# Shared-expert output for token tiles 8 to 11: gated residual add moved from the vector engine to the scalar engine and GpSimd

A Trainium2 kernel in raw Bass, reviewed for correctness before it was run.

## The reference

~~~python
import numpy as np
import jax
import jax.numpy as jnp
def _softmax(x, axis=-1):
    return jax.nn.softmax(x, axis=axis)
def _gelu(x):
    return jax.nn.gelu(x, approximate=True)
def _silu(x):
    return jax.nn.silu(x)
def _sigmoid(x):
    return jax.nn.sigmoid(x)
def _layernorm(x, axis=-1, eps=1e-05):
    m = jnp.mean(x, axis=axis, keepdims=True)
    v = jnp.var(x, axis=axis, keepdims=True)
    return (x - m) / jnp.sqrt(v + eps)
def _scatter_add(tgt, idx, src, axis=0):
    return tgt.at[idx].add(src)
def _segment_sum(src, seg, n):
    return jax.ops.segment_sum(src, seg, n)
kernel_name = 'mk_flamingo_gated_d1_seqx_r4_713eea'
def setup_inputs(seed: int=0):
    np.random.seed(seed)
    _w = jnp.asarray
    def _rec_inputs():
        import jax
        import jax.numpy as jnp
        _rk = jax.random.key(seed)
        x = 7.22e-05 + 1 * jax.random.normal(jax.random.fold_in(_rk, 1), (16, 128, 256), jnp.float32)
        _lenS = 128 - jax.random.randint(jax.random.fold_in(_rk, 7), (16,), 0, max(1, 128 // 4) + 1, jnp.int32)
        _lenS2 = 128 - jax.random.randint(jax.random.fold_in(_rk, 8), (16,), 0, max(1, 128 // 4) + 1, jnp.int32)
        _ctx_1024P = jax.random.normal(jax.random.fold_in(_rk, 11), (16, 16, 256), jnp.float32)
        _ctx_1024c = jax.random.dirichlet(jax.random.fold_in(_rk, 511), 0.3 * jnp.ones((16,), jnp.float32), (16, 128))
        _ctx_1024t = jnp.einsum('bsk,bkd->bsd', _ctx_1024c, _ctx_1024P)
        _ctx_1024t = _ctx_1024t * jax.lax.rsqrt(jnp.mean(jnp.square(_ctx_1024t)) + 1e-12) * 0.953939
        ctx_1024 = -1.39393e-06 + 0.999914 * (_ctx_1024t + 0.3 * jax.random.normal(jax.random.fold_in(_rk, 611), (16, 128, 256), jnp.float32))
        _g = jax.random.normal(jax.random.fold_in(_rk, 9001), (2, 1), jnp.float32)
        _g = jnp.sign(_g) * jnp.maximum(jnp.abs(_g), 1.0) + (_g == 0) * 1.0
        g_xattn = _g[0]
        g_ffn = _g[1]
        return (x, ctx_1024, g_xattn, g_ffn)
    x, ctx_1024, g_xattn, g_ffn = _rec_inputs()
    def _L0_xattn_setup():
        import jax, jax.numpy as jnp
        import numpy as np
        DIM = 256
        CTX_DIM = 256
        HEADS = 16
        DIM_HEAD = 64
        INNER = HEADS * DIM_HEAD
        FF_INNER = 4 * DIM
        EPS = 1e-05
        def layer_norm(x, g, b):
            mu = jnp.mean(x, axis=-1, keepdims=True)
            var = jnp.var(x, axis=-1, keepdims=True)
            return (x - mu) * jax.lax.rsqrt(var + EPS) * g + b
        key = jax.random.key(seed)
        ks = jax.random.split(key, 9)
        b, n, j = (4, 512, 256)
        inp = {'x': jax.random.normal(ks[0], (b, n, DIM), dtype=jnp.float32), 'context': jax.random.normal(ks[1], (b, j, CTX_DIM), dtype=jnp.float32), 'ln_g': jnp.ones((DIM,), jnp.float32), 'ln_b': jnp.zeros((DIM,), jnp.float32), 'cln_g': jnp.ones((CTX_DIM,), jnp.float32), 'cln_b': jnp.zeros((CTX_DIM,), jnp.float32), 'Wq': jax.random.normal(ks[2], (DIM, INNER), dtype=jnp.float32) * DIM ** (-0.5), 'Wkv': jax.random.normal(ks[3], (CTX_DIM, 2 * DIM_HEAD), dtype=jnp.float32) * CTX_DIM ** (-0.5), 'Wo': jax.random.normal(ks[4], (INNER, DIM), dtype=jnp.float32) * INNER ** (-0.5), 'Wff1': jax.random.normal(ks[5], (DIM, 2 * FF_INNER), dtype=jnp.float32) * DIM ** (-0.5), 'Wff2': jax.random.normal(ks[6], (FF_INNER, DIM), dtype=jnp.float32) * FF_INNER ** (-0.5)}
        return inp
    _L0_xattn_all = _L0_xattn_setup()
    _L0_xattn_in = {k: v for k, v in _L0_xattn_all.items() if k in ('ln_g', 'ln_b', 'cln_g', 'cln_b', 'Wq', 'Wkv', 'Wo', 'Wff1', 'Wff2')}
    del _L0_xattn_all
    def _L0_ffn_setup():
        import jax, jax.numpy as jnp
        import numpy as np
        D_MODEL = 256
        HIDDEN = 256
        NUM_EXPERTS = 8
        TOP_K = 2
        key = jax.random.key(seed)
        ks = jax.random.split(key, 10)
        s = 0.02
        return {'x': jax.random.normal(ks[0], (2, 512, D_MODEL), dtype=jnp.float32), 'gate_w': jax.random.normal(ks[1], (NUM_EXPERTS, D_MODEL), dtype=jnp.float32) * s, 'up_w': jax.random.normal(ks[2], (NUM_EXPERTS, D_MODEL, HIDDEN), dtype=jnp.float32) * s, 'up_b': jnp.zeros((NUM_EXPERTS, HIDDEN), dtype=jnp.float32), 'down_w': jax.random.normal(ks[3], (NUM_EXPERTS, HIDDEN, D_MODEL), dtype=jnp.float32) * s, 'down_b': jnp.zeros((NUM_EXPERTS, D_MODEL), dtype=jnp.float32), 'sh_up_w': jax.random.normal(ks[4], (D_MODEL, HIDDEN), dtype=jnp.float32) * s, 'sh_up_b': jnp.zeros((HIDDEN,), dtype=jnp.float32), 'sh_down_w': jax.random.normal(ks[5], (HIDDEN, D_MODEL), dtype=jnp.float32) * s, 'sh_down_b': jnp.zeros((D_MODEL,), dtype=jnp.float32)}
    _L0_ffn_all = _L0_ffn_setup()
    _L0_ffn_in = {k: v for k, v in _L0_ffn_all.items() if k in ('gate_w', 'up_w', 'up_b', 'down_w', 'down_b', 'sh_up_w', 'sh_up_b', 'sh_down_w', 'sh_down_b')}
    del _L0_ffn_all
    return {'x': x, 'ctx_1024': ctx_1024, 'g_xattn': g_xattn, 'g_ffn': g_ffn, 'L0_xattn_ln_g': _L0_xattn_in['ln_g'], 'L0_xattn_ln_b': _L0_xattn_in['ln_b'], 'L0_xattn_cln_g': _L0_xattn_in['cln_g'], 'L0_xattn_cln_b': _L0_xattn_in['cln_b'], 'L0_xattn_Wq': _L0_xattn_in['Wq'], 'L0_xattn_Wkv': _L0_xattn_in['Wkv'], 'L0_xattn_Wo': _L0_xattn_in['Wo'], 'L0_xattn_Wff1': _L0_xattn_in['Wff1'], 'L0_xattn_Wff2': _L0_xattn_in['Wff2'], 'L0_ffn_gate_w': _L0_ffn_in['gate_w'], 'L0_ffn_up_w': _L0_ffn_in['up_w'], 'L0_ffn_up_b': _L0_ffn_in['up_b'], 'L0_ffn_down_w': _L0_ffn_in['down_w'], 'L0_ffn_down_b': _L0_ffn_in['down_b'], 'L0_ffn_sh_up_w': _L0_ffn_in['sh_up_w'], 'L0_ffn_sh_up_b': _L0_ffn_in['sh_up_b'], 'L0_ffn_sh_down_w': _L0_ffn_in['sh_down_w'], 'L0_ffn_sh_down_b': _L0_ffn_in['sh_down_b']}
def reference(x, ctx_1024, g_xattn, g_ffn, L0_xattn_ln_g, L0_xattn_ln_b, L0_xattn_cln_g, L0_xattn_cln_b, L0_xattn_Wq, L0_xattn_Wkv, L0_xattn_Wo, L0_xattn_Wff1, L0_xattn_Wff2, L0_ffn_gate_w, L0_ffn_up_w, L0_ffn_up_b, L0_ffn_down_w, L0_ffn_down_b, L0_ffn_sh_up_w, L0_ffn_sh_up_b, L0_ffn_sh_down_w, L0_ffn_sh_down_b):
    import jax
    import jax.numpy as jnp
    def _L0_xattn_ref(x, context, ln_g, ln_b, cln_g, cln_b, Wq, Wkv, Wo, Wff1, Wff2):
        import jax, jax.numpy as jnp
        import numpy as np
        DIM = 256
        CTX_DIM = 256
        HEADS = 16
        DIM_HEAD = 64
        INNER = HEADS * DIM_HEAD
        FF_INNER = 4 * DIM
        EPS = 1e-05
        def layer_norm(x, g, b):
            mu = jnp.mean(x, axis=-1, keepdims=True)
            var = jnp.var(x, axis=-1, keepdims=True)
            return (x - mu) * jax.lax.rsqrt(var + EPS) * g + b
        scale = DIM_HEAD ** (-0.5)
        xn = layer_norm(x, ln_g, ln_b)
        cn = layer_norm(context, cln_g, cln_b)
        b, n, _ = xn.shape
        q = (xn @ Wq).reshape(b, n, HEADS, DIM_HEAD).transpose(0, 2, 1, 3) * scale
        kv = cn @ Wkv
        k, v = (kv[..., :DIM_HEAD], kv[..., DIM_HEAD:])
        sim = jnp.einsum('bhid,bjd->bhij', q, k)
        attn = jax.nn.softmax(sim, axis=-1)
        out = jnp.einsum('bhij,bjd->bhid', attn, v)
        out = out.transpose(0, 2, 1, 3).reshape(b, n, INNER) @ Wo
        ff = xn @ Wff1
        h, gate = (ff[..., :FF_INNER], ff[..., FF_INNER:])
        out = out + jax.nn.silu(gate) * h @ Wff2
        return out
    def _L0_ffn_ref(x, gate_w, up_w, up_b, down_w, down_b, sh_up_w, sh_up_b, sh_down_w, sh_down_b):
        import jax, jax.numpy as jnp
        import numpy as np
        D_MODEL = 256
        HIDDEN = 256
        NUM_EXPERTS = 8
        TOP_K = 2
        b, s, d = x.shape
        xf = x.reshape(-1, d)
        shared = jax.nn.silu(x @ sh_up_w + sh_up_b) @ sh_down_w + sh_down_b
        logits = xf @ gate_w.T
        scores = jax.nn.softmax(logits, axis=-1)
        topk_w, topk_i = jax.lax.top_k(scores, TOP_K)
        topk_w = topk_w / (topk_w.sum(axis=-1, keepdims=True) + 1e-20)
        comb = (jax.nn.one_hot(topk_i, NUM_EXPERTS, dtype=xf.dtype) * topk_w[..., None]).sum(axis=1)
        h = jnp.einsum('nd,edh->neh', xf, up_w) + up_b
        h = jax.nn.silu(h)
        ye = jnp.einsum('neh,ehd->ned', h, down_w) + down_b
        y = jnp.einsum('ned,ne->nd', ye, comb).reshape(b, s, d)
        return y + shared
    x = x + jnp.tanh(g_xattn[0]) * _L0_xattn_ref(_layernorm(x, axis=-1), ctx_1024, L0_xattn_ln_g, L0_xattn_ln_b, L0_xattn_cln_g, L0_xattn_cln_b, L0_xattn_Wq, L0_xattn_Wkv, L0_xattn_Wo, L0_xattn_Wff1, L0_xattn_Wff2)
    x = x + jnp.tanh(g_ffn[0]) * _L0_ffn_ref(_layernorm(x, axis=-1), L0_ffn_gate_w, L0_ffn_up_w, L0_ffn_up_b, L0_ffn_down_w, L0_ffn_down_b, L0_ffn_sh_up_w, L0_ffn_sh_up_b, L0_ffn_sh_down_w, L0_ffn_sh_down_b)
    return x
_drawn_inputs = setup_inputs
def setup_inputs(seed=0):
    import zlib
    import numpy as np
    out = dict(_drawn_inputs(seed))
    spreads = {'L0_xattn_ln_g': (1.0, 0.2),
     'L0_xattn_ln_b': (0.0, 0.1),
     'L0_xattn_cln_g': (1.0, 0.2),
     'L0_xattn_cln_b': (0.0, 0.1),
     'L0_ffn_up_b': (0.0, 0.8),
     'L0_ffn_down_b': (0.0, 0.1),
     'L0_ffn_sh_up_b': (0.0, 0.602),
     'L0_ffn_sh_down_b': (0.0, 0.1)}
    factors = {}
    for name, (base, spread) in spreads.items():
        noise = np.random.default_rng([zlib.crc32(name.encode()), seed]).standard_normal(out[name].shape)
        drawn = base * np.exp(spread * noise) if base else spread * noise
        out[name] = jnp.asarray(drawn.astype(out[name].dtype))
    for name, factor in factors.items():
        out[name] = (out[name] * factor).astype(out[name].dtype)
    return out
~~~

## The kernel before

This version passed the check below.

Parts that the change does not touch are left out, as marked.

~~~python
from contextlib import ExitStack
import numpy as np
import concourse.bass as bass
from concourse import mybir
F32 = mybir.dt.float32
F32R = mybir.dt.float32r
I32 = mybir.dt.int32
ALU = mybir.AluOpType
ACT = mybir.ActivationFunctionType
AX = mybir.AxisListType
P = 128
NB, D = 16, 256
H, DH = 16, 64
FF = 1024
NE, HID = 8, 256
KT = D // P
NG = NB // 2
GT = 2 * P
NU = 8
NFF = FF // P
EPS = 1e-5
NEWTON = 3
LN_STEPS = 8 + 3 * NEWTON
RSQRT_GUESS = 0x5F3759DF
WO_T = H * DH // P
NEXT = ["K", "V", "QP0", "QP1"]
MIX_PRO = ["TXx", "TXc", "QP0", "QP1", "K", "V"]
MIX_MID = ["FF0", "QP2", "FF1", "FF2", "QP3", "FF3", "FF4", "X1T", "FF5", "GL", "TXc", "FF6", "FF7",
           "TXx"] + NEXT
MIX_FIRST = [n for n in MIX_MID if n not in ("X1T", "GL")]
MIX_LAST = [n for n in MIX_MID if n not in ["TXc", "TXx"] + NEXT] + ["RK"]
# ... lines 32 to 44 left out
CHUNKS_A = ["wkv", "wq0", "wq1", "ff1_0", "ff2_0", "wo_0", "ff1_1", "ff1_2", "ff2_1", "wo_1", "ff1_3"]
EARLY = 6
CHUNK_SLOT = {0: [6], 1: [7], 2: [8], 3: [9], 4: [10]}
LO_ON_POOL = (2, 4, 5, 6, 7, 8, 9, 10)
NSTAGE = 4
NCA = len(CHUNKS_A)
NPOS = 3
PARK_FROM = 2
PARK_STEPS = (2, 4, 5, 7)
STEPS = 4
ST = 4 * P
TPS = ST // P
TILES = 2 * NB + NE - 1
WINDOW = 4
NWIN = (TILES + 1) // WINDOW
SHIFT = 3
assert (TILES - 3) % WINDOW == 0
NTOK = NB * P
REGION = NTOK + P
PAD_ROW = NE * REGION
NPAD = NE - 1
IDLE_ROW = PAD_ROW + NPAD * P
ROW = D + 2 * NE
AHEAD = 2 * GT + P
NTAB = 44
WIN_TILES = 2 * WINDOW
ROUTE_STEPS = 11
EARLY_GROUPS, LATE_GROUPS = 3, 5
USE_X1T, USE_GL = 0, 1
USE_DOWN = [2, 4, 6, 8]
NUSE = 10
RING = 8
def program(nc, x, ctx_in, g_xattn, g_ffn, ln_g, ln_b, cln_g, cln_b, Wq, Wkv, Wo, Wff1, Wff2,
            gate_w, up_w, up_b, down_w, down_b, sh_up_w, sh_up_b, sh_down_w, sh_down_b, out):
    stack = ExitStack()
    with stack:
        def sb(name, shape, dt=F32):
            return stack.enter_context(nc.sbuf_tensor(name, shape, dt))
        def sem(name):
            return stack.enter_context(nc.semaphore(name))
# ... lines 85 to 100 left out
        NROW = 5 + NE
# ... lines 102 to 179 left out
        tile_row = consts[:, 273:274].bitcast(I32)
        this_tile, tile_before = consts[:, 274:275], consts[:, 275:276]
        window_tiles = consts[:, 276:276 + WIN_TILES]
        turns = consts[:, 284:286].bitcast(I32)
        turn_f = consts[:, 286:288]
        tile_sum, window_f = consts[:, 288:289], consts[:, 289:290]
        past, far = consts[:, 290:298], consts[:, 298:306]
        upto = consts[:, 306:306 + NE * NE].rearrange("p (e f) -> p e f", e=NE)
        floor = consts[:, 370:386].rearrange("p (k e) -> p k e", k=2)
        margin = consts[:, 386:410].rearrange("p (k e) -> p k e", k=3)
        opens = consts[:, 410:426].rearrange("p (k e) -> p k e", k=2)
        due = consts[:, 426:450].rearrange("p (k e) -> p k e", k=3)
        tile_past = consts[:, 450:458]
        start_at = consts[0:1, 478:478 + NE].bitcast(I32)
        shares = consts[:, 486:486 + WIN_TILES]
        late_early = consts[:, 494:494 + 2 * NE].rearrange("p (k e) -> p k e", k=2)
        late, early = [late_early[:, k, :] for k in range(2)]
        meta = th[:, 0:2 * TILES].rearrange("p (t n) -> p t n", n=2)
        flat_ct = ct.rearrange("p a n -> p (a n)")
        upto_n = flat_ct[:, 64:64 + NE * NE].rearrange("p (e f) -> p e f", e=NE)
        window_cmp = flat_ct[:, 128:128 + WIN_TILES * (NE - 1)].rearrange("p (k e) -> p k e", k=WIN_TILES)
        window_e = flat_ct[:, 192:192 + WIN_TILES]
        count_i, count_t = slots8[:, 0, 0, :], slots8[:, 0, 1, :]
        ends, ntiles = slots8[:, 1, 0, :], slots8[:, 1, 1, :]
        xg = kz
        hs = ct
        hsT = [wkv, odd_h]
        pad_pairs = [flat_ct[:, 2 * NE * i:2 * NE * (i + 1)].rearrange("p (e k) -> p e k", k=2) for i in range(3)]
        ys = norm_probs.rearrange("p a n -> p (a n)")
        hh = q_t.rearrange("p a m n -> p (a m n)").rearrange("p (s a m n) -> p s a m n", s=2, a=2, m=KT)
        hf = norm_probs.rearrange("p s (m n) -> p s m n", m=KT)
        slot_rows = nc.dram_tensor("slot_rows", (IDLE_ROW + 4 * P, ROW), F32).ap()
        parked = nc.dram_tensor("parked", (NE - PARK_FROM, P, 4, KT * HID), F32).ap()
        bias_copy = nc.dram_tensor("bias_copy", (2, NE, D), F32).ap()
        out_rows = out.rearrange("b p d -> (b p) d")
        bank = [stack.enter_context(nc.psum_tensor(f"bank{i}", [P, 512], F32)) for i in range(8)]
        sc_ps, t_ps, pv_ps, out_ps, mix_ps = bank[0:2], bank[2], bank[3], bank[4], bank[5:8]
        attended = pv_ps[:, 0:GT].rearrange("p (m n) -> p m n", m=2)
        up_ps, dn_ps = bank[0:4], [*bank[5:8], bank[4]]
        rows_in = sem("rows_in")
        gates_loaded = sem("gates_loaded")
        down_rows_in = sem("down_rows_in")
        down_sums_done = sem("down_sums_done")
        down_sums_stored = sem("down_sums_stored")
        x_in = [sem(f"x_in{g}") for g in range(NG)]
        ctx_loaded = sem("ctx_loaded")
        stage_full = [sem(f"stage_full{i}") for i in range(NSTAGE)]
        kv_hi_done = sem("kv_hi_done")
        chunk_hi_done = sem("chunk_hi_done")
        chunk_split_done = [sem(f"chunk_split_done{n}") for n in range(NCA)]
        ring_hi_done = sem("ring_hi_done")
        ring_ready = sem("ring_ready")
        park_hi = sem("park_hi")
        park_lo = sem("park_lo")
        park_stored = sem("park_stored")
        weights_in = sem("weights_in")
        ident_done = sem("ident_done")
        sort_consts = sem("sort_consts")
        zeros_done = sem("zeros_done")
        cols_filled = sem("cols_filled")
        cols_done = sem("cols_done")
# ... lines 241 to 285 left out
        routed = sem("routed")
        starts_done = sem("starts_done")
        pad_done = sem("pad_done")
        pads_stored = sem("pads_stored")
        table_step = sem("table_step")
        bias_stored = sem("bias_stored")
        bias_in = sem("bias_in")
        tile_biased = sem("tile_biased")
        down_biased = sem("down_biased")
        tables_done = sem("tables_done")
        shares_done = sem("shares_done")
        turns_done = sem("turns_done")
        gathered = [sem(f"gathered{i}") for i in range(4)]
        gT_filled = sem("gT_filled")
        xgh_done = sem("xgh_done")
        xg_ready = sem("xg_ready")
        meta_ready = sem("meta_ready")
        tile_up_filled = sem("tile_up_filled")
        tile_silu_done = sem("tile_silu_done")
        hT_filled = sem("hT_filled")
        hTh_done = sem("hTh_done")
        hT_ready = sem("hT_ready")
        tile_down_filled = sem("tile_down_filled")
        y_copied = sem("y_copied")
        y_added = [sem(f"y_added{i}") for i in range(4)]
        up_filled = sem("up_filled")
        silu_done = sem("silu_done")
        hh_done = sem("hh_done")
        h_ready = sem("h_ready")
        last_h_ready = sem("last_h_ready")
        dn_filled = sem("dn_filled")
        gl_filled = sem("gl_filled")
        dn_freed = sem("dn_freed")
        written = sem("written")
        stored = sem("stored")
        block = stack.enter_context(nc.Block())
        def buffer(n):
            if n < NCA:
                i = n % NSTAGE
                return (stage[:, i, :] if i < 2 else spare[:, 0:1024] if i == 2 else slow_stage), i
            i = (3, 0, 1)[n - NCA]
            return (stage[:, i, :] if i < 2 else slow_stage), i
        park_src = stage[:, 0, :].rearrange("p (k n) -> p k n", k=4)
        park_parts = [stage[:, 1 - i, :].bitcast(F32R).rearrange("p (k n) -> p k n", k=4) for i in range(2)]
        def tile_loop(step):
            for t in range(-2, TILES + 3):
                step(t, t % 4)
        def runs(t):
            return 0 <= t < TILES
        def chunk_split(n):
            c, (src, _) = CHUNKS_A[n], buffer(n)
            i = int(c[-1])
            if c.startswith("wq"):
                return src, wq[0][:, i, :], wq[1][:, i, :]
            if c.startswith("ff1"):
                w = [t.rearrange("p k (h n) -> p (k h) n", h=2)[:, :, 256 * i:256 * i + 256] for t in wf1]
                return src.rearrange("p (k n) -> p k n", k=4), w[0], w[1]
            w = [t[:, 4 * i:4 * i + 4, :] for t in (wf2 if c.startswith("ff2") else wo)]
            return src.rearrange("p (k n) -> p k n", k=4), w[0], w[1]
        def expert_split(c):
            dst = shared if c == 0 else experts[:, (c - 1) * 2048:c * 2048].rearrange("p (m k n) -> p m k n", m=4, k=KT)
            return buffer(NCA + c)[0].rearrange("p (m k n) -> p m k n", m=2, k=KT), dst
        def chunk_loads(n):
            s, _ = buffer(n)
            if n >= NCA:
                c = n - NCA
                s = s.rearrange("p (m k n) -> p m k n", m=2, k=KT)
                pair = (sh_up_w, sh_down_w) if c == 0 else (up_w[c - 1], down_w[c - 1])
                return [(s[:, m], w.rearrange("(k p) n -> p k n", p=P)) for m, w in enumerate(pair)]
            name = CHUNKS_A[n]
            if name == "wkv":
# ... lines 357 to 360 left out
            if name.startswith("ff1"):
                src = Wff1.rearrange("(k p) (h n) -> p k h n", p=P, h=2)[:, :, :, 256 * i:256 * i + 256]
                dst = s.rearrange("p (k h n) -> p k h n", k=KT, h=2)
                return [(dst[:, k], src[:, k]) for k in range(KT)]
            w = Wff2 if name.startswith("ff2") else Wo
            return [(s.rearrange("p (k n) -> p k n", k=4), w.rearrange("(k p) n -> p k n", p=P)[:, 4 * i:4 * i + 4, :])]
        def stage_value(n):
            parks = 32 * (NG - 2) if n >= NCA and buffer(n)[1] == 0 else 0
            return 16 * sum(len(chunk_loads(m)) for m in range(n + 1) if buffer(m)[1] == buffer(n)[1]) + parks
        def landed(eng, n):
            eng.wait_ge(stage_full[buffer(n)[1]], stage_value(n))
        def split(eng, n):
            eng.wait_ge(chunk_split_done[n] if n < NCA else ring_ready, 1 if n < NCA else n - NCA + 1)
        def turned_values(b):
            return b[:, 0:2 * P].rearrange("p (i n) -> p i n", i=2)[:, :, DH:P]
        def tiles_of(rows, j):
            return rows[2 + TPS * j:2 + TPS * j + TPS].rearrange("b p d -> p b d")
        def halves(bank_ap, two):
            return bank_ap[:, :].rearrange("p (a n) -> p a n", a=two)
        @block.sync
        def _(sp):
# ... lines 382 to 458 left out
            by_tile = slot_rows.rearrange("(a p) n -> a p n", p=P)
            sp.wait_ge(dn_freed, USE_DOWN[0] + 2)
            sp.dma_start(tiles_of(out, 0), xs[:, 0:TPS, :]).then_inc(written, 16)
            sp.wait_ge(tables_done, 1)
            units = {t: tile_unit(t) for t in range(4)}
# ... lines 464 to 471 left out
        def _(pool):
# ... lines 473 to 565 left out
                        expert_lo(s - 4)
                    if first:
                        for n in CHUNK_SLOT.get(s, []):
                            split_lo(n)
                if not last:
                    transposed_lo(xnT, g * 2 + 4, xnT_ready)
                if first:
                    pool.memset(xrow[:, :, D:ROW], 0.0).then_inc(token_done, 1)
                    pool.wait_ge(token_done, 1)
                    pool.iota(tokens, [[P, 2], [0, NE]], base=0, channel_multiplier=1).then_inc(token_done, 1)
            split_lo(2)
            pool.wait_ge(down_sums_done, 1)
            pool.dma_start(bias_copy[1], down_rows).then_inc(down_sums_stored, 16)
            split_lo(4)
            split_lo(5)
            iteration(0, first=True)
            with pool.Fori(1, NG - 1) as g:
                iteration(g)
            iteration(NG - 1, last=True)
            expert_lo(2)
            pool.wait_ge(pads_stored, 16 * (NE + 1 + NPAD))
            pool.wait_ge(slots_done, NG)
            pool.wait_ge(row_copied, NG)
            pool.wait_ge(token_done, NG + 1)
            for k in range(4):
                send(xrow, k)
            pool.wait_ge(slots_done, NG + 1)
            for k in range(4):
                send(xrow_last, k)
            def store_tiles(j):
                pool.wait_ge(dn_freed, USE_DOWN[j] + 2)
                pool.dma_start(tiles_of(out, j), xs[:, TPS * j:TPS * j + TPS, :]).then_inc(stored, 16)
            for m in range(KT):
                step = TPS - 1
                pool.wait_ge(hh_done, step * KT + m + 1)
                pool.tensor_tensor(hh[:, step % 2, 1, m, :], hf[:, step % 2, m, :], hh[:, step % 2, 0, m, :].bitcast(F32),
                                   ALU.subtract).then_inc(last_h_ready, 1)
            for j in range(1, TPS):
                store_tiles(j)
            pool.wait_ge(written, 16)
            pool.wait_ge(stored, 16 * (TPS - 1))
            for t in range(TILES):
                if t == 1:
                    pool.wait_ge(turns_done, 1)
                if t >= 1:
                    due_1, due_2 = [pool.value_load(turns[t:t + 1, i:i + 1], min_val=0, max_val=16) for i in range(2)]
                if t >= 3:
                    pool.wait_ge(y_added[(t - 3) % 4], 16 * ((t - 3) // 4) + 32)
                if t >= 2:
                    pool.wait_ge(y_added[(t - 2) % 4], due_2 + (16 * ((t - 2) // 4) + 16))
                if t >= 1:
                    pool.wait_ge(y_added[(t - 1) % 4], due_1 + (16 * ((t - 1) // 4) + 16))
                else:
                    for i in range(4):
                        pool.wait_ge(y_added[i], 16)
                pool.wait_ge(y_copied, t + 1)
                pool.sem_inc(send_steps, 1)
                at = (t % RING) * D
                pool.indirect_dma_start(out_rows, bass.IndirectOffsetOnAxis(ap=meta[:, t, 0:1].bitcast(I32), axis=0),
                                        ys[:, at:at + D], None, compute_op=ALU.add).then_inc(y_added[t % 4], 16)
            for i in range(4):
                pool.wait_ge(y_added[i], 16 * len(range(i, TILES, 4)) + 16)
        @block.scalar
        def _(act):
# ... lines 630 to 635 left out
            def transposed_hi(name, g, first, last, dst):
                act.wait_ge(mix_freed, mix_index(name, g, first, last) + 1)
                act.activation(dst[:, :, :], tf[:, :, :], ACT.Copy).then_inc(tfh_done, 1)
            def keys_hi(g, first, last):
                b = mix_ps[mix_bank("K", g, first, last)]
                act.wait_ge(mix_filled, mix_index("K", g, first, last) + 1)
                if g is not None:
                    act.wait_ge(u1_done, g * NU + NU)
                act.activation(kvT[:, :], b[:, 0:GT], ACT.Copy).then_inc(kvT_done, 1)
                for a in range(2):
                    done = act.activation(kz[0][DH * a:DH * a + DH, :, a, :],
                                          b[0:DH, 0:GT].rearrange("p (b n) -> p b n", b=2), ACT.Copy, scale=DH ** -0.5)
                done.then_inc(kh_done, 1)
            def values_hi(g, first, last):
                b = mix_ps[mix_bank("V", g, first, last)]
                act.wait_ge(mix_filled, mix_index("V", g, first, last) + 1)
                if g is not None:
                    act.wait_ge(pv_filled, g * NU + NU)
                act.activation(vv[0][:, :, DH:2 * DH], turned_values(b), ACT.Copy).then_inc(vh_done, 1)
            def queries_hi(pair, g, first, last):
                b = mix_ps[mix_bank(f"QP{pair}", g, first, last)]
                act.wait_ge(mix_filled, mix_index(f"QP{pair}", g, first, last) + 1)
                act.activation(q[0][:, 2 * pair:2 * pair + 2, :], halves(b, 2), ACT.Copy).then_inc(qh_done, 1)
            def attended_hi(u, very_first):
                act.wait_ge(pv_filled, u + 1)
                if not very_first:
                    act.wait_ge(wo_done, u)
                act.activation(oT[0][:, :, :], attended, ACT.Copy).then_inc(oh_done, 1)
            def probs_hi(u, very_first):
                act.wait_ge(pT_filled, u + 1)
                if not very_first:
                    act.wait_ge(pv_filled, u)
                act.activation(pT[0][:, :], t_ps[:, :], ACT.Copy).then_inc(pTh_done, 1)
            def iteration(g, first=False, last=False):
                for s in range(NU + 2):
                    u = g * NU + s
                    if 1 <= s <= NU:
                        act.wait_ge(mix_freed, mix_index(f"FF{s - 1}", g, first, last) + 1)
                        if not (first and s < 3):
                            act.wait_ge(ff2_done, u - 2)
                        act.activation(uT[0][:, (s - 1) % 2, :], uf[:, :], ACT.Copy).then_inc(uh_done, 1)
                    if s == NU + 1 and last:
                        expert_hi(2)
# ... lines 679 to 697 left out
                    if s < NU:
                        b = mix_ps[mix_bank(f"FF{s}", g, first, last)]
                        act.wait_ge(mix_filled, mix_index(f"FF{s}", g, first, last) + 1)
                        if not (first and s == 0):
                            act.wait_ge(u1_done, u)
                        act.activation(th[:, :], b[:, GT:2 * GT], ACT.Tanh, scale=0.5).then_inc(tanh_done, 1)
                    if s in PARK_STEPS and not first and not last:
                        k = PARK_STEPS.index(s)
                        act.wait_ge(stage_full[0], g * 32 + stage_value(8))
                        act.activation(park_parts[0][:, k], park_src[:, k], ACT.Copy).then_inc(park_hi, 1)
                    if s == 0:
                        queries_hi(2, g, first, last)
                    if s == 2:
                        queries_hi(3, g, first, last)
                    if s == 5 and not first:
                        act.wait_ge(x1norm_done, g)
                        act.wait_ge(routed, g * 64)
                        act.activation(xrow[:, :, 0:D], xn[:, 0:2, :], ACT.Copy).then_inc(row_copied, 1)
                    if s in (4, 5) and last:
                        expert_hi(s - 4)
# ... lines 718 to 731 left out
            def x1_hi(g, b):
                act.activation(xmT[0][:, :, bass.ds(g * GT, GT)], halves(b, KT), ACT.Copy).then_inc(xmh_done, 1)
            def second_exp(g):
                act.wait_ge(gap_done, g + 1)
                act.activation(second, gap, ACT.Exp).then_inc(gexp_done, 1)
            def expert_hi(c):
                src, dst = expert_split(c)
                landed(act, NCA + c)
                act.activation(dst[:, 0::2], src, ACT.Copy).then_inc(ring_hi_done, 1)
            def split_hi(n):
                src, hi, _ = chunk_split(n)
                landed(act, n)
                act.activation(hi, src, ACT.Copy).then_inc(chunk_hi_done, 1)
            split_hi(1)
            split_hi(2)
            act.wait_ge(gates_loaded, 32)
            act.activation(gates[:, :], gates_in[:, :], ACT.Tanh).then_inc(gates_done, 1)
            transposed_hi("TXx", None, False, False, xnT[0])
            split_hi(3)
# ... lines 751 to 757 left out
            iteration(0, first=True)
            act.sem_inc(row_copied, 1)
            with act.Fori(1, NG - 1) as g:
                iteration(g)
            iteration(NG - 1, last=True)
            def hidden_hi(step):
                def activate(m):
                    act.wait_ge(up_filled, step * KT + m + 1)
                    if step >= 2:
                        act.wait_ge(h_ready, (step - 2) * KT + m + 1)
                    act.activation(hf[:, step % 2, m, :], up_ps[2 * (step % 2) + m][:, :], ACT.Silu, bias=cols[:, m, 4:5]
                                   ).then_inc(silu_done, 1)
                def high_part(m):
                    act.wait_ge(silu_done, step * KT + m + 1)
                    if m == 0 and step >= 2:
                        act.wait_ge(dn_filled, USE_DOWN[step - 2] + 1)
                    act.activation(hh[:, step % 2, 0, m, :], hf[:, step % 2, m, :], ACT.Copy).then_inc(hh_done, 1)
                if step == TPS - 1:
                    activate(0)
                    activate(1)
                    high_part(0)
                    high_part(1)
                else:
                    for m in range(KT):
                        activate(m)
                        high_part(m)
            hidden_hi(0)
            hidden_hi(1)
            act.wait_ge(dn_filled, USE_X1T + 1)
            x1_hi(NG - 1, dn_ps[USE_X1T % 4])
            second_exp(NG - 1)
            hidden_hi(2)
            hidden_hi(3)
            def tile_step(t, c):
                if runs(t + 2):
                    act.wait_ge(gT_filled, t + 3)
                    act.activation(xg[0][:, c % 2], halves(bank[c % 2], 4)[:, 0:2, :], ACT.Copy).then_inc(xgh_done, 1)
                if runs(t - 1):
                    act.wait_ge(hT_filled, t)
                    act.activation(hsT[0][(c + 1) % 2][:, :, :], halves(bank[4 + (c + 1) % 2], 4)[:, 0:2, :], ACT.Copy
                                   ).then_inc(hTh_done, 1)
                if runs(t - 3):
                    n = t - 3
                    act.wait_ge(down_biased, n + 1)
                    if n >= RING:
                        act.wait_ge(y_added[n % 4], 16 * (n // 4))
                    act.activation(ys[:, (n % RING) * D:(n % RING) * D + D], y_biased[(c + 1) % 2], ACT.Copy,
                                   scale=meta[:, n, 1:2]).then_inc(y_copied, 1)
                if runs(t):
                    act.wait_ge(tile_biased, t + 1)
                    act.activation(hs[:, c % 2, :], biased[c % 2][:, :], ACT.Silu).then_inc(tile_silu_done, 1)
            tile_loop(tile_step)
        @block.vector
        def _(dve):
            def norm_step(call, k, lo, hi, g_ctx, g_x, g_x1, after):
                c = slice(lo, hi)
                if k == 0:
                    if after:
                        dve.wait_ge(*after)
                else:
                    dve.wait_ge(ln_step, ln_base(call) + k)
                if k < 3:
                    tiles = [None if g_ctx is None else [ct[:, i, :] for i in range(2)],
                             None if g_x is None else x_tiles(g_x), None if g_x1 is None else x_tiles(g_x1)][k]
                    if tiles:
                        dve.memset(rt[:, c], 0.0)
                        for i, t in enumerate(tiles):
                            done = dve.bn_stats(bn[:, 2 * k + i, :], t)
                    else:
                        done = dve.memset(rt[:, c], 0.0)
                elif k == 3:
# ... lines 829 to 835 left out
                elif k == 6:
                    dve.tensor_scalar(mean[:, c], mean[:, c], 0.5, None, ALU.mult)
                    for at, a, b in ((slice(0, 2), 1.0, EPS), (slice(2, 4), 1.0 + EPS, EPS * EPS), (slice(4, 6), 1.0, EPS)):
                        if lo <= at.start < hi:
                            done = dve.tensor_scalar(var[:, at], var[:, at], a / D, b, ALU.mult, ALU.add)
                elif k == 7:
                    done = dve.tensor_scalar(ry[:, c].bitcast(I32), var[:, c].bitcast(I32), -0.5, float(RSQRT_GUESS),
# ... lines 843 to 845 left out
                elif k % 3 == 0:
                    done = dve.scalar_tensor_tensor(rt[:, c], rt[:, c], -0.5, var[:, c], ALU.mult, ALU.mult)
                else:
                    done = dve.scalar_tensor_tensor(ry[:, c], rt[:, c], 1.5, ry[:, c], ALU.add, ALU.mult)
                done.then_inc(ln_step, 1)
# ... lines 851 to 889 left out
            def values_lo(g, first, last, gn):
                b = mix_ps[mix_bank("V", g, first, last)]
                dve.wait_ge(vh_done, gn + 1)
                dve.tensor_tensor(vv[1][:, :, DH:2 * DH], turned_values(b), vv[0][:, :, DH:2 * DH].bitcast(F32),
                                  ALU.subtract).then_inc(mix_freed, 1)
            def queries_lo(pair, g, first, last, gn):
                b = mix_ps[mix_bank(f"QP{pair}", g, first, last)]
                dve.wait_ge(qh_done, gn * 4 + (pair + 1))
                dve.tensor_tensor(q[1][:, 2 * pair:2 * pair + 2, :], halves(b, 2),
                                  q[0][:, 2 * pair:2 * pair + 2, :].bitcast(F32), ALU.subtract).then_inc(mix_freed, 1)
            def early_lo(n):
                src, hi, lo = chunk_split(n)
# ... lines 902 to 1148 left out
            for g in range(2, NG):
                dve.wait_ge(x_in[g], 16)
            def counts_so_far(at):
                dve.scalar_tensor_tensor(hist[at], iota_e, -float(REGION), taken, ALU.mult, ALU.add)
            with dve.Fori(1, EARLY_GROUPS + 1) as g:
# ... lines 1154 to 1161 left out
            def hidden_lo(step, ms=(0, 1)):
                for m in ms:
                    dve.wait_ge(hh_done, step * KT + m + 1)
                    dve.tensor_tensor(hh[:, step % 2, 1, m, :], hf[:, step % 2, m, :], hh[:, step % 2, 0, m, :].bitcast(F32),
                                      ALU.subtract).then_inc(h_ready, 1)
            def add_shared(j, pairs_of=(0, 1)):
                for pair in pairs_of:
                    use = USE_DOWN[j] + pair
                    at = xs[:, TPS * j + 2 * pair:TPS * j + 2 * pair + 2, :]
                    dve.wait_ge(dn_filled, use)
                    dve.wait_ge(dn_freed, use)
                    dve.scalar_tensor_tensor(at, halves(dn_ps[use % 4], 2), gates[:, 1:2], at, ALU.mult, ALU.add
                                             ).then_inc(dn_freed, 1)
            links = 0
            def link(ins):
# ... lines 1177 to 1197 left out
            def turn_margins():
# ... lines 1199 to 1201 left out
                dve.scalar_tensor_tensor(margin[:, 1, 0:NE - 1], floor[:, 0, 0:NE - 1], float(P), late[:, 1:], ALU.add, ALU.max)
                for k, at in enumerate((this_tile, tile_before)):
                    done = dve.tensor_scalar(opens[:, k, 0:NE - 1], ends[:, 0:NE - 1], at, 16.0, ALU.is_equal, ALU.mult)
                link(done)
            def turn_table():
# ... lines 1207 to 1219 left out
            hidden_lo(0)
            dve.wait_ge(dn_filled, USE_X1T + 1)
            x1_lo(g, dn_ps[USE_X1T % 4]).then_inc(dn_freed, 1)
            hidden_lo(1)
            gl = dn_ps[USE_GL % 4]
            dve.wait_ge(gl_filled, 1)
            dve.tensor_copy(lgT_last, gl[0:NE, 0:GT]).then_inc(lgt_done, 1)
            link(take_logits(g, gl))
            best_logits(g)
            best_experts(g)
            expert_numbers(g)
            hot_choices(g)
            choose(g)
            choice_total(g)
            choice_inverse(g)
            choice_weights(g)
            weight_parts(g)
            weight_sums(g, xrow_last)
            dve.wait_ge(ranks_filled, NG)
            token_ranks(gl[:, GT + 2 * NE:]).then_inc(dn_freed, 1)
            dve.wait_ge(dn_freed, USE_GL + 1)
            slot_parts(g)
            slot_sums(g)
            dve.wait_ge(routed, 64 * NG)
            slot_numbers(g)
            add_shared(0)
            hidden_lo(2)
            dve.wait_ge(pad_done, 3)
            dve.wait_ge(pads_stored, 16 * (NE + 1 + NPAD))
            tables()
            add_shared(1)
            window_table()
            dve.wait_ge(tables_done, 2)
            experts_of = dve.value_load(window[0:1, 0:1])
            add_shared(2)
            add_shared(3, (0,))
            turn_margins()
            def tile_step(t, c):
                nonlocal experts_of
                w, k = divmod(max(t - 2, 0), WINDOW)
                k += min(t - 2, 0)
                def pick_meta(n, at):
                    e = dve.snap((experts_of >> (SHIFT * at)) & (NE - 1))
                    dve.tensor_copy(meta[:, n, :], rows_g[:, n % 4, bass.ds(e * 2 + D, 2)]).then_inc(meta_ready, 1)
                if t > 2 and k == 0:
                    experts_of = dve.value_load(window[w:w + 1, 0:1])
                if t == 0:
                    dve.wait_ge(bias_in, 32)
                if runs(t):
                    e = dve.snap((experts_of >> (SHIFT * (k + 2))) & (NE - 1))
                    dve.wait_ge(tile_up_filled, t + 1)
                    dve.tensor_tensor(biased[c % 2][:, :], bank[2 + c % 2][:, 0:HID], up_bias[:, bass.ds(e * HID, HID)],
                                      ALU.add).then_inc(tile_biased, 1)
                if runs(t + 2):
                    dve.wait_ge(xgh_done, t + 3)
                    dve.tensor_tensor(xg[1][:, c % 2], halves(bank[c % 2], 4)[:, 0:2, :], xg[0][:, c % 2].bitcast(F32),
                                      ALU.subtract).then_inc(xg_ready, 1)
                if runs(t - 1):
                    dve.wait_ge(hTh_done, t)
                    dve.tensor_tensor(hsT[1][(c + 1) % 2][:, :, :], halves(bank[4 + (c + 1) % 2], 4)[:, 0:2, :],
                                      hsT[0][(c + 1) % 2][:, :, :].bitcast(F32), ALU.subtract).then_inc(hT_ready, 1)
                if t == -1:
                    add_shared(3, (1,))
                if t == 0:
                    pick_meta(0, 0)
# ... lines 1285 to 1299 left out
        def _(pe):
# ... lines 1301 to 1315 left out
            def norm_T(name, g, first, last, gn):
                b = mix(name, g, first, last)
                isx = name == "TXx"
                pe.wait_ge(xnorm_done if isx else cnorm_done, gn + 1)
                transposes(b, xn[:, 0:2] if isx else xn[:, 2:4]).then_inc(mix_filled, 1)
            def keys(g, first, last, gn):
                b = mix("K", g, first, last)
# ... lines 1323 to 1328 left out
            def values(g, first, last, gn):
# ... lines 1330 to 1333 left out
                done.then_inc(mix_filled, 1)
            def queries(pair, g, first, last, gn):
                b = mix(f"QP{pair}", g, first, last)
                pe.wait_ge(xnT_ready, gn + 1)
# ... lines 1338 to 1508 left out
            iteration(NG - 1, last=True)
            def down_bank(use):
                if use >= 4:
                    pe.wait_ge(dn_freed, use - 3)
                return dn_ps[use % 4]
            def shared_up(j, parts=((0, 0), (0, 1), (1, 0), (1, 1))):
                for m, k in parts:
# ... lines 1516 to 1519 left out
                    if k == KT - 1:
                        done.then_inc(up_filled, 1)
            def shared_down(j, tiles=range(TPS)):
                if j < TPS - 1:
                    pe.wait_ge(h_ready, KT * j + KT)
                else:
                    pe.wait_ge(last_h_ready, KT)
                for t in tiles:
# ... lines 1528 to 1532 left out
                    if t % 2 == 1:
                        done.then_inc(dn_filled, 1)
            def expert_w(e):
                def w(m, k, at, n):
                    return experts[:, bass.ds(e * 2048 + ((m * KT + k) * HID + at), n)]
                return w
# ... lines 1539 to 1547 left out
            pe.wait_ge(x1norm_done, NG)
            transposes(down_bank(USE_X1T), xrow_last).then_inc(dn_filled, 1)
            shared_up(2, ((1, 0), (1, 1)))
            gl = down_bank(USE_GL)
            pe.wait_ge(dn_freed, USE_X1T + 1)
            logits(gl, NG - 1).then_inc(gl_filled, 1)
            shared_down(0, (0,))
# ... lines 1555 to 1565 left out
            def tile_step(t, c):
# ... lines 1567 to 1569 left out
                if t == -2:
                    pe.wait_ge(silu_done, KT * (TPS - 1))
                if t == 0:
                    pe.wait_ge(silu_done, KT * TPS)
                    pe.wait_ge(ring_ready, NPOS)
                    pe.wait_ge(weights_in, 16 * (NE - PARK_FROM))
                if t in (1, 2):
                    pe.wait_ge(dn_freed, USE_DOWN[3] if t == 1 else NUSE)
                if t > 2 and k == 0:
                    experts_of = pe.value_load(window[w:w + 1, 0:1])
# ... lines 1580 to 1610 left out
_INS = ["x", "ctx_1024", "g_xattn", "g_ffn", "L0_xattn_ln_g", "L0_xattn_ln_b", "L0_xattn_cln_g", "L0_xattn_cln_b",
# ... lines 1612 to 1614 left out
def kernel(**inputs):
# ... lines 1616 to 1619 left out
    for name in _INS:
        a = np.ascontiguousarray(inputs[name])
        arrays[f"in_{name}"] = a
        args.append(nc.dram_tensor(f"in_{name}", a.shape, mybir.dt.from_np(a.dtype), kind="ExternalInput").ap())
    args.append(nc.dram_tensor("out_x", (4 + NB, P, D), F32, kind="ExternalOutput").ap())
# ... lines 1625 to 1628 left out
~~~

## The change

The vector engine is busy between the end of routing and the start of the expert tile loop, so one of its four shared-expert epilogues, `add_shared(2)`, is taken off it. The scalar engine reads the two PSUM banks of step 2, multiplies them by the gate and writes `scaled_rows`, a view of the first half of `norm_probs` that the hidden layer no longer needs. It then frees the banks through `dn_freed`. GpSimd, which cannot read PSUM, adds those rows into `xs` and stores the four tiles.

~~~diff
--- before.py
+++ after.py
@@ -206,8 +206,9 @@
         hsT = [wkv, odd_h]
         pad_pairs = [flat_ct[:, 2 * NE * i:2 * NE * (i + 1)].rearrange("p (e k) -> p e k", k=2) for i in range(3)]
         ys = norm_probs.rearrange("p a n -> p (a n)")
         hh = q_t.rearrange("p a m n -> p (a m n)").rearrange("p (s a m n) -> p s a m n", s=2, a=2, m=KT)
+        scaled_rows = norm_probs[:, 0, :].rearrange("p (t n) -> p t n", t=TPS)
         hf = norm_probs.rearrange("p s (m n) -> p s m n", m=KT)
         slot_rows = nc.dram_tensor("slot_rows", (IDLE_ROW + 4 * P, ROW), F32).ap()
         parked = nc.dram_tensor("parked", (NE - PARK_FROM, P, 4, KT * HID), F32).ap()
         bias_copy = nc.dram_tensor("bias_copy", (2, NE, D), F32).ap()
@@ -312,8 +313,10 @@
         silu_done = sem("silu_done")
         hh_done = sem("hh_done")
         h_ready = sem("h_ready")
         last_h_ready = sem("last_h_ready")
+        scaled = sem("scaled")
+        scaled_added = sem("scaled_added")
         dn_filled = sem("dn_filled")
         gl_filled = sem("gl_filled")
         dn_freed = sem("dn_freed")
         written = sem("written")
@@ -592,9 +595,16 @@
             pool.wait_ge(slots_done, NG + 1)
             for k in range(4):
                 send(xrow_last, k)
             def store_tiles(j):
-                pool.wait_ge(dn_freed, USE_DOWN[j] + 2)
+                if j == 2:
+                    for pair in range(2):
+                        at = xs[:, TPS * j + 2 * pair:TPS * j + 2 * pair + 2, :]
+                        pool.wait_ge(scaled, pair + 1)
+                        pool.tensor_tensor(at, at, scaled_rows[:, 2 * pair:2 * pair + 2, :], ALU.add).then_inc(scaled_added, 1)
+                    pool.wait_ge(scaled_added, 2)
+                else:
+                    pool.wait_ge(dn_freed, USE_DOWN[j] + 2)
                 pool.dma_start(tiles_of(out, j), xs[:, TPS * j:TPS * j + TPS, :]).then_inc(stored, 16)
             for m in range(KT):
                 step = TPS - 1
                 pool.wait_ge(hh_done, step * KT + m + 1)
@@ -787,8 +797,18 @@
             x1_hi(NG - 1, dn_ps[USE_X1T % 4])
             second_exp(NG - 1)
             hidden_hi(2)
             hidden_hi(3)
+            for pair in range(2):
+                use = USE_DOWN[2] + pair
+                act.wait_ge(dn_filled, use)
+                if pair == 0:
+                    act.wait_ge(h_ready, KT * TPS - KT)
+                act.wait_ge(dn_freed, use)
+                act.activation(scaled_rows[:, 2 * pair:2 * pair + 2, :], halves(dn_ps[use % 4], 2), ACT.Copy,
+                               scale=gates[:, 1:2]).then_inc(scaled, 1)
+                act.wait_ge(scaled, pair + 1)
+                act.sem_inc(dn_freed, 1)
             def tile_step(t, c):
                 if runs(t + 2):
                     act.wait_ge(gT_filled, t + 3)
                     act.activation(xg[0][:, c % 2], halves(bank[c % 2], 4)[:, 0:2, :], ACT.Copy).then_inc(xgh_done, 1)
@@ -1250,9 +1270,8 @@
             add_shared(1)
             window_table()
             dve.wait_ge(tables_done, 2)
             experts_of = dve.value_load(window[0:1, 0:1])
-            add_shared(2)
             add_shared(3, (0,))
             turn_margins()
             def tile_step(t, c):
                 nonlocal experts_of
~~~

## The check

The check is the build for the chip, then a run in the instruction-level simulator with its race detector on. The run must end, and the outputs must be finite and agree with the reference within bounds. The ways it can end:

A. it passes
B. a data race: two accesses to the same memory (SBUF, PSUM or DRAM) that nothing orders, a PSUM bank conflict among them
C. a semaphore race: a wait that different increments can meet, or an increment or clear that is not ordered with a wait and can change what the wait sees
D. deadlock or hang: instructions wait on each other for ever, whether the build finds the cycle, the simulator stops, or the run times out
E. NaN or inf turns up in an output or on the way
F. wrong values: finite, but they differ from the reference by more than the check allows
G. a read of memory that was never written or still holds another tile's data, or an access out of bounds
H. the build refuses the kernel: no space, an operand or instruction that the hardware rules do not allow, or a check of the builder such as low-precision accumulation
I. the chip stops the program with an error

## The review, before the run

**Reuse of `norm_probs[:, 0, :]`, the largest risk.** Three views use this memory after the last `iteration`: `hf[:, 0]` (hidden steps 0 and 2), the new `scaled_rows`, and `ys`. `ys` is `norm_probs` flattened, with `RING` = 8 slots of 256 columns. Slot n for n = 0..3 is therefore exactly `scaled_rows[:, n, :]`.

- Entry is safe. The vector engine's last read of `hf[:, 0]` is `hidden_lo(2)`. The scalar engine waits `h_ready` >= `KT * TPS - KT` = 6, which is three steps of two increments. That also covers its own `high_part` reads, through `hh_done`.
- Exit is not covered. GpSimd reads `scaled_rows` in `store_tiles(2)`. The scalar engine next writes the same bytes at t = 3..6 with `act.activation(ys[:, (n % RING) * D:...` for n = 0..3.
- Before that write the scalar engine waits on `gT_filled`, `hT_filled`, `down_biased` and `tile_biased`, which come from PE and the vector engine. The only wait tied to GpSimd, `y_added`, is under `if n >= RING`.
- The add increments `scaled_added`, and only GpSimd waits on that. `stored` is likewise seen waited on only by GpSimd.
- The next outgoing GpSimd signal is `send_steps` at t = 0, after `pool.wait_ge(y_copied, 1)`. That is already behind the `ys` slot 0 write, so no hidden waiter on `send_steps` can supply the order.
- PE's waits `dn_freed` >= 8 and >= 10 do not help. Increments 7 and 8 now come from `act.sem_inc(dn_freed, 1)`, which proves that PSUM was read, not that GpSimd consumed the SBUF copy.

In time, GpSimd probably finishes well before t = 3, so values would likely be right. A detector that follows semaphores would still report the pair.

**`dn_freed` counts.** X1T and GL give 1 and 2, step 0 gives 3 and 4, step 1 gives 5 and 6. The scalar engine waits for 6 and raises it to 7, then waits for 7 and raises it to 8. `add_shared(3, (0,))` waits for 8. Two engines increment the semaphore, but every increment is ordered after the previous one, so each wait has one meaning.

**`dn_filled`.** GL uses `gl_filled`, so the step 2 pairs are increments 6 and 7. `act.wait_ge(dn_filled, use)` with `use` = 6, 7 is right.

**PSUM banks.** Uses 6 and 7 are `dn_ps[2]` = bank 7 and `dn_ps[3]` = bank 4. `act.wait_ge(scaled, pair + 1)` makes the read complete before the bank is freed. PE touches bank 4 at t = 1 after `dn_freed` >= 8, and waits for 10 at t = 2. Safe.

**Deadlock.** The scalar engine waits before its tile loop for `add_shared(1)`, `hidden_lo(2)` and the step 2 down projection. In the code shown, none of these needs a scalar tile step. GpSimd's `last_h_ready` work precedes its stores and needs only `hidden_hi(3)`, which the scalar engine issues earlier. No cycle seen.

**`xs` and the store.** `pool.wait_ge(scaled_added, 2)` orders both adds before the DMA. Tiles 8..11 are disjoint from the other stores, and earlier vector writes are ordered through `dn_freed` and `scaled`.

**Operands.** Input, output and addend are all [P, 2, 256]. Copy with a [P, 1] scale is already used for `ys`. GpSimd touches SBUF only, as the Trainium skill's "PSUM — Partial Sum Buffer" page requires. `gates` was written much earlier and is ordered back to the scalar engine through the vector engine.

**Numerics and initialisation.** One extra fp32 rounding would be harmless. All four rows are written before they are read.

Least trusted place: the GpSimd read of `scaled_rows` against the scalar engine's first four `ys` writes.

A 9%, B 82%, C 3%, D 3%, E 0.5%, F 1%, G 0.5%, H 0.7%, I 0.3%

Forecast: B.

## The result

The version failed with a data race.

~~~text
RaceCondition: Single-core race (core 0)
WRITE(norm_probs) without proper synchronization with prior op READ(norm_probs) which is Pool instruction #295, but this WRITE is only synchronized with Pool instructions through #293.
Prior Instruction I-1193 :  PL TensorTensor wait:S[scaled]>=1 out=[dt.float32@xs_set+3072:[[5120, 128], [1, 512]]] in=[dt.float32@xs_set+3072:[[5120, 128], [1, 512]], dt.float32@norm_probs_set:[[2048, 128], [1, 512]]] op=AluOpType.add  update:S[scaled_added]++1
Current Instruction I-3053 : ACT Activation wait:S[down_biased]>=1 out=[dt.float32@norm_probs_set:[[2048, 128], [1, 256]]] in=[dt.float32@xs_set+512:[[5120, 128], [1, 256]], 0, dt.float32@th_set+1:[[256, 128], [1, 1]], 0] func=ActivationFunctionType.Copy  update:S[y_copied]++1
~~~

## The repair

A later version passed the same check. Against the failing version:

~~~diff
--- before.py
+++ after.py
@@ -813,18 +813,20 @@
                     act.wait_ge(gT_filled, t + 3)
                     act.activation(xg[0][:, c % 2], halves(bank[c % 2], 4)[:, 0:2, :], ACT.Copy).then_inc(xgh_done, 1)
                 if runs(t - 1):
                     act.wait_ge(hT_filled, t)
                     act.activation(hsT[0][(c + 1) % 2][:, :, :], halves(bank[4 + (c + 1) % 2], 4)[:, 0:2, :], ACT.Copy
                                    ).then_inc(hTh_done, 1)
                 if runs(t - 3):
                     n = t - 3
                     act.wait_ge(down_biased, n + 1)
+                    if n == 0:
+                        act.wait_ge(scaled_added, 2)
                     if n >= RING:
                         act.wait_ge(y_added[n % 4], 16 * (n // 4))
                     act.activation(ys[:, (n % RING) * D:(n % RING) * D + D], y_biased[(c + 1) % 2], ACT.Copy,
                                    scale=meta[:, n, 1:2]).then_inc(y_copied, 1)
                 if runs(t):
                     act.wait_ge(tile_biased, t + 1)
                     act.activation(hs[:, c % 2, :], biased[c % 2][:, :], ACT.Silu).then_inc(tile_silu_done, 1)
             tile_loop(tile_step)
         @block.vector
~~~

## Why

**The fault.** `scaled_rows` is `norm_probs[:, 0, :]`. `ys` is the same buffer, flattened and cut into `RING` = 8 slots of `D` = 256 columns, so slots 0 to 3 of `ys` are the four rows of `scaled_rows`.

The change gave this memory a new reader on another engine:

`pool.tensor_tensor(at, at, scaled_rows[:, 2 * pair:2 * pair + 2, :], ALU.add).then_inc(scaled_added, 1)`

The scalar engine fills `scaled_rows`, and `pool.wait_ge(scaled, pair + 1)` orders that fill before the read. Nothing orders the read before the next write. That write is in the scalar engine's tile loop under `runs(t - 3)`, into `ys[:, (n % RING) * D:(n % RING) * D + D]`, first for n = 0, at t = 3. Its wait on `y_added` stands under `if n >= RING`, so it does not apply to n = 0..7. `scaled_added` was waited on only by GpSimd itself.

**The message.** The prior instruction is the `PL TensorTensor` with `wait:S[scaled]>=1`, reading `norm_probs_set` from offset 0 for 512 elements. That is the add of pair 0. The current instruction is the `ACT Activation` writing 256 elements of `norm_probs_set` from offset 0 and incrementing `y_copied`, with a scale at `th_set+1`, which is `meta[:, 0, 1:2]`. That is `ys` slot 0, n = 0.

The write is synchronized with Pool only through #293, and the read is #295. In code order, the second subtract on `last_h_ready`, the DMA of `store_tiles(1)` and the pair 0 add follow one another. If each wait is folded into the instruction after it, as the printed instructions show theirs, they are #293, #294 and #295. That numbering is an inference. It fits the code: PE waits `last_h_ready` before the last down projection, so later PE signals carry Pool's progress up to the subtracts and no further.

**Why the earlier version was clean.** `add_shared(2)` read PSUM and wrote `xs` on the vector engine, without touching `norm_probs`. The Pool reads of that buffer shown between the last `iteration` and the loop over `TILES` were the two subtracts on `hf[:, 1]`, which lies under slots 4 to 7, and they signalled PE through `last_h_ready`. The indirect DMAs in that loop read `ys` slots, whose reuse the `y_added` wait guards.

`dn_freed` could not stand in for the missing order. In the new code its increments 7 and 8 come from the scalar engine after the PSUM read. They say the bank is free, not that GpSimd has consumed the copy in SBUF.

**The repair.** It is one condition: at n == 0, `act.wait_ge(scaled_added, 2)`.
- The count of 2 covers both adds, hence all four rows.
- Slots 1 to 3 are written later in the scalar engine's own program order, so one wait serves them too.
- From n = 8 on, the existing `y_added` wait guards slot reuse.

The wait adds no cycle in the code shown. The adds need `scaled`, which the scalar engine raises before its tile loop, and GpSimd reaches them before its own loop over `TILES`. The repaired version ran to the end and passed.

This is a cure: the write now waits for completion of the very instructions that read the memory. The repair contains nothing else.

**What is not settled.** The simulator reported the first pair only. The writes of slots 2 and 3 against the pair 1 add had the same gap by the code, but no run shows a separate report. Nor is it shown whether any value would have come out wrong.

## On a chip

The hazard is real on a chip: the Trainium skill's page "Trainium Architecture — The Big Picture" says that engines run independently and that unsynchronized access to the same memory is a real hazard. If GpSimd were late, it could add routed-expert rows in place of the gated shared-expert rows to some or all of tiles 8 to 11. The code suggests that the adds normally finish well before the scalar engine's t = 3, so harm might be rare; no timing is shown.

## The review in hindsight

The review named the exact pair that the tool reported: the GpSimd read of `scaled_rows` against the scalar engine's first `ys` writes. The deciding step was to lay the views over one another ("Slot n for n = 0..3 is therefore exactly `scaled_rows[:, n, :]`") and then ask separately about entry and exit. It found that `scaled_added` had no waiter but GpSimd, which the diff alone proves because the semaphore is new. It also found that `send_steps` at t = 0 comes too late to help.

It was right, too, that `dn_freed` proves only that PSUM was read. One small gap: it did not say how far the scalar engine is in fact ordered after Pool. `last_h_ready`, through PE, carries that order up to the subtracts just before the adds, which fits the tool's "through #293".

## What to carry to other kernels

When work moves to another engine through a staging buffer borrowed from other views, check both ends: that the old readers are done before the staging write, and that the new reader is done before the next owner's first write. A semaphore that only the incrementing engine waits on gives the others no order by itself; order can reach them through a later signal of that engine which they do wait on, if it comes before their access. A signal raised when the source has been read, here the PSUM bank, says nothing of the staging copy; check that the next writer is ordered after the consumer's own completion, by a wait on its count or on a signal that follows it.
